# A change to a kernel

A Trainium2 kernel in raw Bass. Each change is traced through the code before it is run; then its result is given, and at the end why.

## The inputs

From the reference program:

~~~python
kernel_name = 'mk_vit_tower_cls_d1_tok_img1024_r4_911b40'
~~~

The reference program's inputs, by name, type and shape:

~~~text
x: float32 [32, 3, 256, 256]
cls_tok: float32 [1, 1, 256]
L0_tok_scharr: float32 [2, 1, 3, 3]
L0_attn_W1: float32 [256, 1024]
L0_attn_b1: float32 [1024]
L0_attn_W2: float32 [256, 256]
L0_attn_b2: float32 [256]
L0_attn_gamma: float32 [256]
L0_attn_beta: float32 [256]
L0_ffn_r1_w: float32 [128, 262]
L0_ffn_r1_b: float32 [128]
L0_ffn_r2_w: float32 [32, 128]
L0_ffn_w_up: float32 [32, 1024, 256]
L0_ffn_w_down: float32 [32, 256, 512]
L0_ffn_a_up: float32 [16, 256, 256]
L0_ffn_a_down: float32 [16, 256, 128]
~~~

## The kernel

This version passes the check below. Parts that the changes do not touch are left out, as marked.

~~~python
from contextlib import ExitStack
import numpy as np
import concourse.bass as bass
from concourse import mybir
P = 128
C3 = 3
D = 256
R = 256
S = R + 1
H = 16
DH = D // H
NE = 32
# ... lines 13 to 17 left out
SLOTS = 384
ROW = 259
LN_EPS = 1e-5
GRAY = (0.2989, 0.587, 0.114)
CAP_FACTOR = 1.25
OOB = 1 << 20
GW = 260
HB = 36
GSZ = GW * (R - 32 + HB)
GTOT = -(-2 * GSZ // P) * P
AW = R + 2
# ... lines 29 to 52 left out
def constants(nb):
    c = np.zeros((P, NC_), np.float32)
    p = np.arange(P)
    c[:, CI:CI + 128] = np.eye(128)
    for dy in range(3):
        for r in range(32):
            c[[HB * dx + r + dy for dx in range(3)], CSH + dy * 32 + r] = 1
# ... lines 60 to 74 left out
    c[:, CIE:CIE + 32] = np.arange(32) - 64
    c[:, CSB] = e * SLOTS - 1 - OOB
# ... lines 77 to 85 left out
    c[:, CEM:CEM + 96] = (nb * S + S + p)[:, None] + np.tile(np.arange(3) * P, NE)[None, :]
    c[:, CIO:CIO + 128] = np.arange(128)
# ... lines 88 to 95 left out
def build(nc, x, cls_rows, w1, b1uv, b1qk, w2, b2, gb, taps, r1w, r1s, r1m, r1b, r2w, wexp, consts, out,
          NB=32, CAP=321):
    f32, f32r, bf16, i32 = mybir.dt.float32, mybir.dt.float32r, mybir.dt.bfloat16, mybir.dt.int32
    ALU, ACT, AX = mybir.AluOpType, mybir.ActivationFunctionType, mybir.AxisListType
    NT = 2 * NB
    NTOK = NB * S
# ... lines 102 to 104 left out
    with ctx:
        names = set()
        def sb(name, shape, dt=f32):
            return ctx.enter_context(nc.sbuf_tensor(name, shape, dt))
        def sem(name):
            assert name not in names
            names.add(name)
            return ctx.enter_context(nc.semaphore(name))
        def dram(name, shape, dt=f32):
            return nc.dram_tensor(name, shape, dt, kind="Internal").ap()
        token_rows = dram("token_rows", [NTOK + SLOTS, ROW])
        pre_dram = dram("pre_dram", [NB, P, R])
        gray_dram = dram("gray_dram", [GTOT])
# ... lines 118 to 126 left out
        def s1(name, shape, dt=f32):
            return ph1.enter_context(nc.sbuf_tensor(name, shape, dt))
# ... lines 129 to 132 left out
        band = s1("band", [3 * HB, 2, 32])
# ... lines 134 to 138 left out
        cls_s = [s1(f"cls_s{i}", [64, R], f32r) for i in range(2)]
# ... lines 140 to 143 left out
        halo = [s1(f"halo{i}", [3 * HB, 8, R]) for i in range(2)]
# ... lines 145 to 152 left out
        sq = s1("sq", [P, 2, 2])
        ps_all = ctx.enter_context(nc.psum_tensor("ps_s", [P, 2, 2, 2, D], f32))
        ps_s = [ps_all[:, i] for i in range(2)]
        ps_av = [ctx.enter_context(nc.psum_tensor(f"ps_av{i}", [P, 512], f32)) for i in range(2)]
        ps_f = [ctx.enter_context(nc.psum_tensor(f"ps_f{i}", [P, 512], f32)) for i in range(2)]
        def wait(eng, s, value):
            if isinstance(value, int) and value <= 0:
                return
            eng.wait_ge(s, value)
        def mm3(o, lhs, rhs, first, last):
            lh, ll = lhs
            rh, rl = rhs
# ... lines 165 to 170 stand in the diff
        w2f = stage[:, 2048:2560].rearrange("p (k n) -> p k n", k=2)
        r1f = stage[:, 2560:2816].rearrange("p (k n) -> p k n", k=2)
        tapf = stage[0:3 * HB, 2816:2822]
        gbf = stage[:, 2834:2838]
        b2f = stage[:, 2840:3096]
        betaf = stage[:, 3096:3352].rearrange("p (k n) -> p k n", k=2)
        w2g = stage[:, 3352:3864].rearrange("p (k n) -> p k n", k=2)
        clsf = stage[:, 4248:4504]
        clsn = stage[:, 4504:4760]
        clst = stage[:, 4760:5016].rearrange("p (k n) -> p k n", k=2)
        qkcf = stage[:, 5016:5144].rearrange("p (m n) -> p m n", m=4)
        vcf = stage[:, 5656:6168]
        sccf = stage[:, 6168:6184]
        r1stf = stage[0:96, 6184:6312]
# ... lines 185 to 191 stand in the diff
                (cst[:, :], consts), (w1f, w1.rearrange("(k p) n -> p k n", p=P)), (w2f, w2.rearrange("(k p) n -> p k n", p=P)),
                (r1f, r1w.rearrange("(k p) n -> p k n", p=P)), (r1mf, r1m), (tapf, taps), (gbf, gb), (b2f, b2), (clsf, cls_rows),
                (b1uv_sb[:, :], b1uv), (b1qk_sb[:, :], b1qk), (r1b_c[:, :], r1b), (r2w_sb[:, :], r2w),
            ]
            @block.sync
# ... lines 197 to 210 stand in the diff
                nc.gpsimd.memset(r1stf, 0.0).then_inc(su_pool, 1)
                nc.gpsimd.memset(stw[:, :, :], 0.0)
                nc.gpsimd.memset(stats8[:, :, :], 0.0)
                nc.gpsimd.memset(n05[:, 0:2], -0.5)
                nc.gpsimd.memset(n05[:, 2:6], 0.5)
                nc.gpsimd.memset(cw[:, :, :], 0.0)
                nc.gpsimd.memset(vcf, 0.0).then_inc(su_pool, 1)
                pool.wait_ge(su_dve, 3)
                pool.wait_ge(su_pool, 2)
                nc.gpsimd.tensor_tensor(rs["z"][:, 0:1], ve["z"][:, 0:1], n05[:, 0:1], ALU.pow).then_inc(su_pool, 1)
            @block.vector
            def _(dve):
                tally = [0]
                def link(ins):
# ... lines 225 to 232 stand in the diff
                link(nc.vector.tensor_copy(w1s[:, 0, :, :], w1f))
                dve.wait_ge(su_pool, 3)
                link(nc.vector.tensor_scalar(clsn, clsf, mv["z"][:, 0, 0:1], rs["z"][:, 0:1], ALU.subtract, ALU.mult))
                for kt in range(2):
                    nc.vector.scalar_tensor_tensor(r1f[:, kt, :], r1mf, 1.0 / D, r1f[:, kt, :], ALU.mult, ALU.add)
# ... lines 238 to 243 stand in the diff
                nc.vector.tensor_tensor(w2s[:, 1, :, :], w2g, w2s[:, 0, :, :].bitcast(f32), ALU.subtract)
                for dy in range(3):
                    for f in range(2):
                        shift = cst[0:3 * HB, CSH + 32 * dy:CSH + 32 * dy + 32]
                        tap = tapf[:, f * 3 + dy:f * 3 + dy + 1]
                        if dy == 0:
                            last = nc.vector.tensor_scalar(band[:, f, :], shift, tap, None, ALU.mult)
                        else:
# ... lines 252 to 259 stand in the diff
                dve.wait_ge(su_act, 1)
                dve.wait_ge(su_pool, 2)
                for t in range(2):
                    nc.vector.memset(ps_av[t][:, :], 0.0)
                for a in range(2):
                    nc.vector.tensor_scalar(cw[:, a, :], cst[:, CMK:CMK + 32], qkcf[:, 2 + a, 0:1], None, ALU.mult)
                    nc.vector.tensor_scalar(cw[:, 2 + a, 0:8], cst[:, CQM:CQM + 8], qkcf[:, a, 0:1], None, ALU.mult)
                    nc.vector.tensor_scalar(bk4[:, 2 * a:2 * a + 2], b1qk_sb[:, 2:4], cst[:, CE2 + a:CE2 + a + 1], None, ALU.mult)
                link(nc.vector.tensor_tensor(
                    vcf[0:64, :].rearrange("p (e c x) -> p e c x", e=2, c=8)[:, :, :, 0:DH],
                    cst[0:64, CMV:CMV + 512].rearrange("p (e c x) -> p e c x", e=2, c=8)[:, :, :, 0:DH],
# ... lines 271 to 273 left out
                dve.wait_ge(r1s_loaded, 48)
                link(nc.vector.tensor_scalar(r1stf, r1stf, cst[0:96, CRS:CRS + 1], None, ALU.mult))
                link(nc.vector.tensor_copy(r1st[:, :], r1stf))
                nc.vector.scalar_tensor_tensor(r1st[:, :], r1st[:, :].bitcast(f32), cst[0:96, CM2:CM2 + 1], r1stf, ALU.mult, ALU.add)
                dve.wait_ge(su_act, 2)
                link(nc.vector.tensor_tensor(ccv[0:32, :].rearrange("p (h d) -> p h d", d=DH),
                                             uvc[0:32, 256:512].rearrange("p (h d) -> p h d", d=DH),
                                             sccf[0:32, :].unsqueeze(2).to_broadcast([32, H, DH]), ALU.mult))
            @block.tensor
            def _(pe):
                pe.wait_ge(su_dve, 5)
# ... lines 285 to 291 stand in the diff
                                                clst[:, kt, 0:32], start=kt == 0, stop=kt == 1)
                last.then_inc(su_pe, 1)
                for kt in range(2):
                    nc.tensor.matmul(ps_f[1][:, :], clst[:, kt, :], w1f[:, kt, 0:512], start=kt == 0, stop=kt == 1)
                for kt in range(2):
                    last = nc.tensor.matmul(ps_av[0][:, 0:256], betaf[:, kt, :], w2f[:, kt, :], start=kt == 0, stop=kt == 1)
                last.then_inc(su_pe, 1)
                pe.wait_ge(su_dve, 14)
                for a in range(2):
                    last = nc.tensor.matmul(ps_av[1][0:32, 8 * a:8 * a + 8], qkcf[:, a, :], cw[:, a, 0:8], start=True, stop=True)
# ... lines 302 to 318 stand in the diff
        h0b = [h0b_all[:, i] for i in range(4)]
        xn = s1("xn", [P, 2, D])
        xt = s1("xt", [P, 2, 2, D], f32r)
        q2 = [s1(f"q2{i}", [P, 2, D]) for i in range(2)]
        k2 = [s1(f"k2{i}", [P, 2, 2, D]) for i in range(2)]
        uv_all = s1("uv", [P, 2, 2, 512])
        uv = [uv_all[:, i] for i in range(2)]
        at = s1("at", [P, 4, 4, 2, AW])
        clf = s1("clf", [P, R])
        avs = s1("avs", [P, 4, AW])
        y = s1("y", [P, 2, D])
        z = s1("z", [P, 2, D])
        zt = s1("zt", [P, 2, 2, D], f32r)
        h2 = s1("h2", [P, 2, D])
        xf = s1("xf", [P, 2, D])
# ... lines 334 to 341 stand in the diff
        clt_ps, clt_out = sem("clt_ps"), sem("clt_out")
        cls_kept, avt_ps, y_done = (sem(n) for n in ("cls_kept", "avt_ps", "y_done"))
        stat_z, ve_z, rs_z, z_done, zt_ps, zt_hi, zt_done, w2_ps, h2_done, h2_out = (sem(n) for n in ("stat_z", "ve_z", "rs_z", "z_done", "zt_ps", "zt_hi", "zt_done", "w2_ps", "h2_done", "h2_out"))
        stat_h, ve_h, rs_h, xf_done, xf_out, axf_done = (sem(n) for n in ("stat_h", "ve_h", "rs_h", "xf_done", "xf_out", "axf_done"))
        ratio_a, ratio, sq_root, mins, st_raw, st_hi, st_done, st_ps, xft_ps, xft_hi, xft_done, stt_done, r1_ps, pre_done = (sem(n) for n in ("ratio_a", "ratio", "sq_root", "mins", "st_raw", "st_hi", "st_done", "st_ps", "xft_ps", "xft_hi", "xft_done", "stt_done", "r1_ps", "pre_done"))
        pre_out = sem("pre_out")
# ... lines 348 to 353 stand in the diff
        UNITS = ["B0", "A0", "E", "D0", "D1", "G0", "B1", "D2", "A1", "D3", "B2", "B3", "B4", "D4"]
        LAG = {"E": 0, "G": -2, "D": -1, "B": 1, "A": 2}
        READ = {"B0": (xt_done, 1, 1), "E": (cls_act, 1, 1), "D0": (y_done, 2, 1), "D1": (y_done, 2, 2),
                "A0": (abs_done, 2, 1), "G0": (pre_done, 1, 1), "B1": (qk_act, 2, 1), "D2": (zt_done, 1, 1),
                "B2": (qk_act, 2, 2), "A1": (abs_done, 2, 2), "D3": (h2_done, 1, 1),
                "B3": (uv_sum, 2, 1), "B4": (uv_sum, 2, 2), "D4": (xft_done, 1, 1)}
        def bank_free(pe, n, unit):
            k = UNITS.index(unit) - 2
            for _ in range(14):
                step, u = (n, UNITS[k]) if k >= 0 else (n - 1, UNITS[k + 14])
                m = step + LAG[u[0]]
                if has(m):
                    s, per, ev = READ[u]
                    pe.wait_ge(s, m * per + ev)
                    return
                k -= 2
                if k < -14:
                    return
        def bank(unit):
            return ps_f[UNITS.index(unit) % 2]
        images = ExitStack()
        block = images.enter_context(nc.Block())
        @block.tensor
# ... lines 377 to 383 stand in the diff
                        last = nc.tensor.matmul(bank(unit)[32 * j:32 * j + 32, 256 * f:256 * f + 256], band[:, f, :],
                                                halo[r % 2][:, 4 * hf + j, :], start=True, stop=True)
                last.then_inc(conv_done, 1)
            def transposes(n, unit, src, ready, value, done):
                pe.wait_ge(ready, value)
                bank_free(pe, n, unit)
                for hf in range(2):
                    for kt in range(2):
                        last = nc.tensor.transpose(bank(unit)[:, kt * 256 + hf * 128:kt * 256 + hf * 128 + 128],
                                                   src[:, hf, kt * 128:kt * 128 + 128], ident)
                last.then_inc(done, 1)
# ... lines 395 to 412 left out
            def cls_scores(n, r, m):
                bank_free(pe, n, "E")
                for a in range(2):
                    nc.tensor.matmul(bank("E")[32 * a:32 * a + 32, 0:R], cw[:, a, :], q2[r % 2][:, a, :], start=True, stop=True)
                for e in range(2):
                    for a in range(2):
                        last = nc.tensor.matmul(bank("E")[64 + 32 * a:96 + 32 * a, 0:R], cw[:, 2 + a, :], k2[r % 2][:, e, a, :],
# ... lines 420 to 436 left out
            def weighted(n, r, m, t):
# ... lines 438 to 444 left out
                for kt in range(2):
                    for j in range(4):
                        h = 8 * a + 2 * j + e
                        last = nc.tensor.matmul(o[32 * j:32 * j + 16, 0:R + 1], uv[r % 2][:, kt, 256 + h * 16:256 + h * 16 + 16],
                                                at[:, t, j, kt, 0:R + 1], start=kt == 0, stop=kt == 1)
# ... lines 450 to 537 left out
        def _(act):
            def body(n, r):
                a, b, c, d, e, gm = n + 2, n + 1, n, n - 1, n - 2, n + 3
                def silu_scores(t):
                    act.wait_ge(scores, 4 * c + t + 1)
                    wait(act, av_ps, 4 * (c - 1) + t + 1)
                    for i in range(2):
                        nc.scalar.activation(at[:, t, 2 * i:2 * i + 2, :, 0:R].rearrange("p j k q -> p (j k) q"),
                                             ps_s[i][:, :, :, :].rearrange("p j k q -> p (j k) q"), ACT.Silu).then_inc(attn, 1)
                def abs_edges(hf):
                    act.wait_ge(conv_done, 2 * a + hf + 1)
                    wait(act, h0_done, 2 * a + hf - 1)
                    nc.scalar.activation(edge[:, hf, :, :].rearrange("p f q -> p (f q)"), bank(("A0", "A1")[hf])[:, :], ACT.Abs).then_inc(abs_done, 1)
# ... lines 551 to 556 left out
                def silu_k():
                    act.wait_ge(qk_ps, 2 * b + 2)
                    for t in range(2):
                        for par in range(2):
                            last = nc.scalar.activation(k2[(r + 1) % 2][:, par, t, :], bank("B2")[:, 256 * t:256 * t + 256], ACT.Silu,
                                                        bias=bk4[:, 2 * par + t:2 * par + t + 1], scale=cst[:, CE2 + par:CE2 + par + 1])
# ... lines 563 to 568 left out
                def av_copy(t):
# ... lines 570 to 573 left out
                    nc.scalar.activation(avs[:, t, 0:R + 1], ps_av[t % 2][:, 0:R + 1], ACT.Copy).then_inc(av_out, 1)
                def turned_hi(dst, unit, ready, read, free, m, done):
                    act.wait_ge(ready, m + 1)
                    wait(act, read, free)
                    nc.scalar.activation(dst[:, 0, :, :].rearrange("p k t -> p (k t)"), bank(unit)[:, :], ACT.Copy).then_inc(done, 1)
# ... lines 579 to 584 left out
                if has(c):
                    act.wait_ge(cls_ps, c + 1)
                    wait(act, clt_ps, c)
                    wait(act, cls_ready, c)
                    wait(act, avt_ps, 2 * (c - 1))
                    nc.scalar.activation(clf[:, :], bank("E")[:, 0:R], ACT.Silu)
                    nc.scalar.activation(cls_s[r % 2][:, :], bank("E")[0:64, 0:R], ACT.Silu).then_inc(cls_act, 1)
                    silu_scores(1)
                    act.wait_ge(clt_ps, c + 1)
                    wait(act, av_ps, 4 * c)
                    nc.scalar.activation(at[:, :, :, :, R].rearrange("p (e a) j k -> p e a (j k)", a=2),
                                         ps_av[1][:, 320:448].rearrange("p (a e x) -> p e a x", a=2, e=8)[:, 0:2, :, :], ACT.Copy).then_inc(clt_out, 1)
                if has(e):
# ... lines 598 to 608 stand in the diff
                    act.wait_ge(r1_ps, e + 1)
                    wait(act, pre_out, 16 * e)
                    nc.scalar.activation(pre[:, :], bank("G0")[:, 0:256], ACT.Copy).then_inc(pre_done, 1)
                if has(c):
                    av_copy(0)
                if has(d):
                    turned_hi(zt, "D2", zt_ps, w2_ps, d, d, zt_hi)
                if has(c):
                    silu_scores(2)
                if has(a):
                    abs_edges(1)
                if has(c):
# ... lines 621 to 640 left out
        def _(dve):
# ... lines 642 to 659 left out
            def body(n, r):
                a, b, c, d, e, gm = n + 2, n + 1, n, n - 1, n - 2, n + 3
                def edges(hf):
                    dve.wait_ge(abs_done, 2 * a + hf + 1)
                    if hf == 0:
                        wait(dve, h0b_done, a)
                    nc.vector.tensor_tensor(h0[:, hf, :], edge[:, hf, 0, :], edge[:, hf, 1, :], ALU.add).then_inc(h0_done, 1)
# ... lines 667 to 681 left out
                if has(c):
                    dve.wait_ge(cls_act, c + 1)
                    nc.vector.scalar_tensor_tensor(cls_s[r % 2][:, :], cls_s[r % 2][:, :].bitcast(f32), cst[0:64, CLC:CLC + 1], clf[0:64, :],
                                                   ALU.mult, ALU.add).then_inc(cls_ready, 1)
                if has(d):
                    gated(0)
                    gated(1)
                if has(e):
                    dve.wait_ge(st_hi, e + 1)
                    nc.vector.scalar_tensor_tensor(stt[:, :], stt[:, :].bitcast(f32), cst[0:96, CM3:CM3 + 1], bank("G0")[0:96, 256:512],
                                                   ALU.mult, ALU.add).then_inc(stt_done, 1)
# ... lines 693 to 710 stand in the diff
                    dve.wait_ge(h0b_done, d + 1)
                    wait(dve, h2_out, 32 * d)
                    nc.vector.tensor_tensor(h2[:, :, :], bank("D3")[:, :].rearrange("p (a q) -> p a q", a=2), h0b[(r - 1) % 4][:, :, :],
                                            ALU.add).then_inc(h2_done, 1)
                    dve.wait_ge(h2_done, d + 1)
                    norm_stats(h2, "h", bnh, stat_h, ve_h, LN_EPS, d)
                if has(a):
                    edges(1)
                    dve.wait_ge(h0_done, 2 * a + 2)
                    norm_stats(h0, "a", bna, stat_a, ve_a, LN_EPS, a)
                if has(d):
# ... lines 722 to 737 left out
                if has(d):
# ... lines 739 to 745 left out
                    nc.vector.tensor_scalar(stats8[:, :, 1], sq[:, :, 1], (float(D) / (D - 1)) ** 0.5, None, ALU.mult)
                    nc.vector.tensor_scalar(stats8[:, :, 4], sq[:, :, 1], float(D) ** 0.5, None, ALU.mult).then_inc(st_raw, 1)
# ... lines 748 to 751 left out
                if has(c):
                    dve.wait_ge(av_out, 4 * c + 4)
                    mine = clsav[:, :, c] if isinstance(c, int) else clsav[:, :, bass.ds(c, 1)].rearrange("p t o -> p (t o)")
                    nc.vector.tensor_copy(mine, avs[:, :, R]).then_inc(cls_kept, 1)
            steps(dve, body)
        @block.gpsimd
        def _(pool):
# ... lines 759 to 761 left out
            def body(n, r):
# ... lines 763 to 772 left out
                if has(a):
                    pool.wait_ge(h0_done, 2 * a + 2)
                    wait(pool, h2_done, a - 3)
                    nc.gpsimd.tensor_tensor(h0b[(r + 2) % 4][:, :, :], h0[:, :, :],
                                            bias2[:, :].unsqueeze(1).to_broadcast([P, 2, D]), ALU.add).then_inc(h0b_done, 1)
                if has(d):
                    wait(pool, st_raw, d)
                    pool.wait_ge(rs_h, d + 1)
                    nc.gpsimd.tensor_tensor(sq[:, :, 0], mv["h"][:, :, 1], rs["h"][:, :], ALU.mult).then_inc(ratio_a, 1)
                    pool.wait_ge(ratio_a, d + 1)
                    nc.gpsimd.tensor_tensor(sq[:, :, 1], sq[:, :, 0], rs["h"][:, :], ALU.mult).then_inc(ratio, 1)
                    pool.wait_ge(ratio, d + 1)
                    nc.gpsimd.tensor_tensor(sq[:, :, 1], sq[:, :, 1], n05[:, 2:4], ALU.pow).then_inc(sq_root, 1)
# ... lines 786 to 815 stand in the diff
                        sp.dma_start(out[bass.ds(d * S + 1 + 128 * hf, 128), :], h2[:, hf, :]).then_inc(h2_out, 16)
                    sp.wait_ge(xf_done, d + 1)
                    for hf in range(2):
                        sp.dma_start(token_rows[bass.ds(d * S + 1 + 128 * hf, 128), 0:D], xf[:, hf, :]).then_inc(xf_out, 16)
            steps(sp, body)
            sp.wait_ge(h2_out, 32 * NB)
            sp.wait_ge(xf_out, 32 * NB)
            sp.wait_ge(pre_out, 16 * NB)
        images.close()
        def chain(eng, s):
            tally = [0]
            def link(ins, value=None):
                tally[0] += 1
                assert value is None or value == tally[0], (value, tally[0])
                ins.then_inc(s, 1)
                eng.wait_ge(s, tally[0])
# ... lines 832 to 837 left out
        hid_load = [sem(f"hid_load{c}") for c in range(4)]
        hid_act = sem("hid_act")
# ... lines 840 to 843 left out
        cls_load, ct_dve, ct_pe, ct_pool, ct_act, cls_var, cls_out = (sem(n) for n in ("cls_load", "ct_dve", "ct_pe", "ct_pool", "ct_act", "cls_var", "cls_out"))
        B = slice(0, NB)
        clsr = h0[:, 0, :]
        by_image = token_rows[0:NTOK, :].rearrange("(b s) w -> b s w", s=S)
        Z_, ZT_, VH_, XF_, SQ_, ST_, XT_, PRE_ = 6, 8, 11, 12, 16, 20, 23, 24
        @block.sync
        def _(sp):
            sp.dma_start(h0[:, 1, :], cls_rows).then_inc(cls_load, 16)
            for c in range(4):
                sp.dma_start(hid[c][:, 0:TI * P].rearrange("p (m t) -> p m t", t=R),
                             pre_dram[c * JN:(c + 1) * JN].rearrange("m p t -> p m t")).then_inc(hid_load[c], 16)
            sp.wait_ge(ct_dve, VH_)
            sp.dma_start(out[0:NTOK, :].rearrange("(b s) w -> b s w", s=S)[:, 0, :], h2[B, 0, :]).then_inc(cls_out, 16)
# ... lines 857 to 860 left out
        def _(dve):
# ... lines 862 to 878 left out
            zps = ps_f[0][:, 0:256].rearrange("p (k t) -> p k t", k=2)
# ... lines 880 to 882 left out
            link(nc.vector.tensor_tensor(h2[B, 0, :], ps_f[1][B, 0:256], clsr[B, :], ALU.add))
# ... lines 884 to 891 left out
            nc.vector.tensor_scalar(sq[B, 0, 0:1], mv["x"][B, 0, 1:2], float(D) / (D - 1), None, ALU.mult)
# ... lines 893 to 898 left out
            link(nc.vector.tensor_scalar(stats8[B, 0, 4:5], sq[B, 0, 1:2], float(D) ** 0.5, None, ALU.mult))
# ... lines 900 to 909 left out
            link(nc.vector.tensor_copy(pre_cls[:, :], ps_f[1][:, 256:384]), PRE_)
# ... lines 911 to 934 left out
        def _(pe):
# ... lines 936 to 944 left out
            for kt in range(2):
                last = nc.tensor.transpose(ps_f[0][:, 128 * kt:128 * kt + 128], z[:, 0, kt * 128:kt * 128 + 128], ident)
# ... lines 947 to 949 left out
            for kt in range(2):
                last = mm3(ps_f[1][:, 0:256], (zt[:, 0, kt, 0:128], zt[:, 1, kt, 0:128]), (w2s[:, 0, kt, :], w2s[:, 1, kt, :]), kt == 0, kt == 1)
# ... lines 952 to 954 left out
            for kt in range(2):
                last = nc.tensor.transpose(ps_f[0][:, 128 * kt:128 * kt + 128], xf[:, 0, kt * 128:kt * 128 + 128], ident)
# ... lines 957 to 961 left out
            for kt in range(2):
                mm3(ps_f[1][:, 256:384], (r1ws[:, 0, kt, :], r1ws[:, 1, kt, :]), (xft[:, 0, kt, 0:128], xft[:, 1, kt, 0:128]), kt == 0, False)
            nc.tensor.matmul(ps_f[1][:, 256:384], r1st[:, :], stt[:, 0:128], start=False, stop=True).then_inc(ct_pe, 1)
# ... lines 965 to 975 left out
        up_load = [sem("up_load0"), sem("up_load1")]
        down_load = [sem("down_load0"), sem("down_load1")]
        router = ExitStack()
        def s2(name, shape, dt=f32):
            return router.enter_context(nc.sbuf_tensor(name, shape, dt))
# ... lines 981 to 988 left out
        def region(at_, shape, dt=f32):
            n = int(np.prod(shape[1:])) // (2 if dt == bf16 else 1)
# ... lines 991 to 1048 left out
        banks = [ps_av[0], ps_av[1], ps_f[0], ps_f[1]]
# ... lines 1050 to 1061 left out
        rt_dve, d_ready, gap_ready, exp_done, gap_done, meta_ready, score_ready, clsk_ready = (sem(n) for n in (
            "rt_dve", "d_ready", "gap_ready", "exp_done", "gap_done", "meta_ready", "score_ready", "clsk_ready"))
        se_ps, secls_ps, se_act, se_ready, cand_set, counted, signs, totals, cut_set = (sem(n) for n in (
            "se_ps", "secls_ps", "se_act", "se_ready", "cand_set", "counted", "signs", "totals", "cut_set"))
        sign_done, x_act, x_dve, sum_ps, off_step, off_set, v_ready, kept_ready, vt_ps, vcls_ps = (sem(n) for n in (
            "sign_done", "x_act", "x_dve", "sum_ps", "off_step", "off_set", "v_ready", "kept_ready", "vt_ps", "vcls_ps"))
        hot_hi, hip_done, hot_done, inv_ps, meta_out = (sem(n) for n in ("hot_hi", "hip_done", "hot_done", "inv_ps", "meta_out"))
# ... lines 1069 to 1081 left out
        def _(act):
# ... lines 1083 to 1087 left out
            for b in range(2, 4):
                last = nc.scalar.activation(se[:, 2 * b:2 * b + 2, 1:S], banks[b][:, :].rearrange("p (j s) -> p j s", j=2), ACT.Copy)
            last.then_inc(se_act, 1)
            act.wait_ge(se_ready, 1)
            for b in range(BITS - 1):
                act.wait_ge(cand_set, b + 1)
                with nc.allow_low_precision(reason="whole numbers below 2048"):
                    nc.scalar.activation(junk_a, score_a, ACT.Sign, bias=cand[:, 0:1].bitcast(f32), scale=-1.0,
                                         accum_out=tally2[:, 1:2]).then_inc(signs, 1)
            act.wait_ge(cut_set, 1)
            nc.scalar.activation(weighed[:, SCV:CH], score_e[:, SCV:CH], ACT.Sign, bias=cutf[:, 0:1], scale=-1.0).then_inc(sign_done, 1)
            act.wait_ge(sign_done, 1)
            nc.scalar.activation(cand_x[:, SCV:CH], weighed[:, SCV:CH], ACT.Relu, bias=one_c[:, 0:1], scale=-float(LEV - 1),
                                 accum_out=cnt_a[:, 1:2]).then_inc(x_act, 1)
            act.wait_ge(sum_ps, 1)
            nc.scalar.activation(above_n[:, 0:1], ps_s[1][:, 0, 0, 3:4], ACT.Identity, bias=big_c[:, 0:1], scale=1.0 / LEV).then_inc(off_step, 1)
# ... lines 1104 to 1107 left out
            for k in range(2):
                act.wait_ge(hot_hi, k + 1)
                for hf in range(2):
                    o, i = (t[:, 0:NT, 0:H3].rearrange("p (j f c) h -> p f j c h", f=2, c=4)[:, hf] for t in (hi_pt[k], at_hi[k]))
                    nc.scalar.activation(o, i, ACT.Copy, scale=cst[:, CP1 + hf:CP1 + hf + 1])
                nc.scalar.activation(hi_pt[k][:, NT, 0:H3], at_hi[k][:, NT, :], ACT.Copy, scale=0.0).then_inc(hip_done, 1)
        @block.tensor
        def _(pe):
# ... lines 1116 to 1146 left out
            for k in range(2):
                pe.wait_ge(hip_done, k + 1)
                for i, (q0, q1) in enumerate(pieces):
                    pe.wait_ge(hot_done, len(pieces) * k + i + 1)
                    for q in range(q0, q1):
                        last = nc.tensor.matmul(ps_f[0][:, 0:2 * H3], at_lo[k][:, q, :], hi_pt[k][:, q, :],
# ... lines 1153 to 1155 left out
        def _(dve):
            tally = {}
            def link(ins, s=rt_dve):
                tally[s] = tally.get(s, 0) + 1
                ins.then_inc(s, 1)
                dve.wait_ge(s, tally[s])
# ... lines 1162 to 1214 left out
            for b in range(BITS):
# ... lines 1216 to 1223 left out
                if last_b:
                    link(nc.vector.tensor_scalar(takei[:, :], ps_s[1][:, 0, 0, 0:1], float(CAP), 1.0, ALU.is_ge, ALU.mult))
                else:
                    link(nc.vector.tensor_scalar(takef[:, :], ps_s[1][:, 0, 0, 0:1], 2.0, ps_s[1][:, 0, 0, 1:2], ALU.mult, ALU.is_ge))
                if b < 22:
                    link(nc.vector.scalar_tensor_tensor(cand[:, :], takef[:, :], float(bit), base[:, :], ALU.mult, ALU.add), cand_set)
                else:
                    if not last_b:
                        link(nc.vector.tensor_scalar(takei[:, :], takef[:, :], float(bit), None, ALU.mult))
                    link(nc.vector.tensor_tensor(to[0][:, :], base[:, :], takei[:, :], ALU.bitwise_or), to[1])
            link(nc.vector.tensor_scalar(cutf[:, :], cut[:, :].bitcast(f32), TINY, None, ALU.max), cut_set)
            link(nc.vector.tensor_scalar(cand_x[:, 0:SCV], score_e[:, 0:SCV], cutf[:, 0:1], float(LEV - 1), ALU.is_gt, ALU.mult))
# ... lines 1236 to 1264 left out
            link(nc.vector.scalar_tensor_tensor(slot_i[:, :, :], slot1[:, :, :], float(CAP), slot1[:, :, :], ALU.is_le, ALU.mult))
# ... lines 1266 to 1280 left out
            nc.vector.tensor_scalar(vacant[:, :], ps_f[0][:, H3:2 * H3], 0.0, None, ALU.is_equal)
            link(nc.vector.tensor_scalar(source[:, :], ps_f[0][:, H3:2 * H3], float(S), -float(S), ALU.mult, ALU.add))
            nc.vector.tensor_tensor(vacant[:, :], vacant[:, :], cst[:, CEM:CEM + H3], ALU.mult)
            link(nc.vector.tensor_tensor(source[:, :], source[:, :], ps_f[0][:, 0:H3], ALU.add))
            link(nc.vector.tensor_tensor(slot_token[:, :], source[:, :], vacant[:, :], ALU.add))
            link(nc.vector.memset(slot_token[0:1, 0:H3:3], NTOK))
# ... lines 1287 to 1292 left out
        def s3(name, shape, dt=f32):
            return experts.enter_context(nc.sbuf_tensor(name, shape, dt))
# ... lines 1295 to 1305 left out
        xe_load = [sem("xe_load0"), sem("xe_load1")]
        w_hi_up, w_hi_dn, w_lo_up, w_lo_dn, xet_ps, xet_hi, xet_done = (sem(n) for n in ("w_hi_up", "w_hi_dn", "w_lo_up", "w_lo_dn", "xet_ps", "xet_hi", "xet_done"))
        up_ps, gate_act, h_done, h_hi, h_lo, down_ps, ye_done = (sem(n) for n in ("up_ps", "gate_act", "h_done", "h_hi", "h_lo", "down_ps", "ye_done"))
        w_part, w_ready, added, tail_clear = (sem(n) for n in ("w_part", "w_ready", "added", "tail_clear"))
# ... lines 1310 to 1313 left out
        def there(m):
            return not isinstance(m, int) or 0 <= m < NE
# ... lines 1316 to 1325 left out
        def load_count(m, r, per):
            return (m // 2 + 1) * per if isinstance(m, int) else (m + (2 - r)) * (per // 2)
        @block.sync
        def _(sp):
            def load_up(m, r):
                if there(m):
                    if isinstance(m, int) and m == 2:
                        sp.wait_ge(xe_load[0], 16 * ST)
                    wait(sp, w_lo_up, UPP * (m - 1))
                    sp.dma_start(raw[r][:, 0:WDN], wexp[bass.ds(m, 1), :, 0:WDN].rearrange("o p w -> (o p) w")).then_inc(up_load[r], 16)
            def load_down(m, r):
                if there(m):
                    wait(sp, w_lo_dn, DNP * (m - 1))
                    sp.dma_start(raw[r][:, WDN:WCOL], wexp[bass.ds(m, 1), :, WDN:WCOL].rearrange("o p w -> (o p) w")).then_inc(down_load[r], 16)
            def body(n, r):
                if not isinstance(n, int) or n >= 0:
# ... lines 1342 to 1345 left out
        def _(pe):
# ... lines 1347 to 1395 left out
            def turn(m, r):
# ... lines 1397 to 1400 left out
                for kt in range(2):
                    for st, (s0, w) in enumerate(slot_tiles):
                        last = nc.tensor.transpose(ps_f[kt][:, s0:s0 + w], xe[r][0:w, st, kt * 128:kt * 128 + 128], ident[0:w, 0:w])
                    last.then_inc(xet_ps, 1)
            def body(n, r):
# ... lines 1406 to 1408 left out
                if isinstance(n, int) and n == NE:
# ... lines 1410 to 1423 left out
        def _(act):
# ... lines 1425 to 1429 left out
            def split_up(m, r, k, first=False):
                if not there(m) or isinstance(m, int) and m < 2 and not first:
# ... lines 1432 to 1436 left out
                nc.scalar.activation(whi[r][:, lo:hi], raw[r][:, lo:hi], ACT.Copy).then_inc(w_hi_up, 1)
            def split_down(m, r, k):
# ... lines 1439 to 1444 left out
                nc.scalar.activation(whi[r][:, lo:hi], raw[r][:, lo:hi], ACT.Copy).then_inc(w_hi_dn, 1)
            def weigh(m, r, st):
# ... lines 1447 to 1453 left out
                nc.scalar.activation(ye[r][0:w, st, :], ps_av[(ST * r + st) % 2][0:w, 0:D], ACT.Copy,
                                     scale=weight[r][0:w, st:st + 1]).then_inc(ye_done, 1)
            def turned_hi(m, r):
# ... lines 1457 to 1459 left out
                for kt in range(2):
                    act.wait_ge(xet_ps, 2 * m + kt + 1)
                    nc.scalar.activation(xet[r][:, 0, kt, :], ps_f[kt][:, 0:CW], ACT.Copy).then_inc(xet_hi, 1)
            def body(n, r):
                if isinstance(n, int) and n == -1:
# ... lines 1465 to 1492 left out
        def _(dve):
# ... lines 1494 to 1517 left out
            def row_weight(m, r):
                dve.wait_ge(xe_load[r], load_count(m, r, 16 * ST))
                wait(dve, ye_done, ST * (m - 1))
                mine = cst[:, CIO + m:CIO + m + 1] if isinstance(m, int) else cst[:, bass.ds(m + CIO, 1)]
# ... lines 1522 to 1525 left out
            def turned_lo(m, r):
                if not there(m):
                    return
                for kt in range(2):
                    dve.wait_ge(xet_hi, 2 * m + kt + 1)
                    last = nc.vector.tensor_tensor(xet[r][:, 1, kt, :], ps_f[kt][:, 0:CW], xet[r][:, 0, kt, :].bitcast(f32), ALU.subtract)
                last.then_inc(xet_done, 1)
            def up_lo(m, r, k, first=False):
                if there(m) and (first or not isinstance(m, int) or m >= 2):
# ... lines 1535 to 1538 left out
            def body(n, r):
                if isinstance(n, int) and n == -1:
# ... lines 1541 to 1567 left out
        def _(pool):
            last_row = pool.to_reg(NTOK + SLOTS - 1)
            def gather(m):
# ... lines 1571 to 1575 left out
                for st, (s0, w) in enumerate(slot_tiles):
                    nc.gpsimd.indirect_dma_start(
                        out=xe[r][0:w, st, :], out_offset=None, in_=token_rows,
                        in_offset=bass.IndirectOffsetOnAxis(ap=slot_token[0:w, 3 * m + st:3 * m + st + 1], axis=0),
# ... lines 1580 to 1586 left out
            for m in range(NE):
                gather(m + 2)
                wait(pool, added, 16 * ST * m)
                for st, (s0, w) in enumerate(slot_tiles):
                    pool.wait_ge(ye_done, ST * m + st + 1)
                    nc.gpsimd.indirect_dma_start(
                        out=out, out_offset=bass.IndirectOffsetOnAxis(ap=slot_token[0:w, 3 * m + st:3 * m + st + 1], axis=0),
# ... lines 1594 to 1599 left out
def layouts(x, cls_tok, scharr, W1, b1, W2, b2, gamma, beta, r1_w, r1_b, r2_w, w_up, w_down, a_up, a_down):
    def spread(t):
        return np.broadcast_to(t.reshape(1, -1), (P, t.size))
# ... lines 1603 to 1605 left out
    def two(t):
        return np.repeat(t, NE // NG, 0)
    arrays = dict(
# ... lines 1609 to 1613 left out
        gb=np.concatenate([gamma.reshape(2, P).T, beta.reshape(2, P).T], 1),
        taps=np.repeat(scharr.reshape(2, 3, 3).transpose(2, 0, 1).reshape(3, 6), HB, 0), r1w=r1_w.T[0:D], r1s=r1_w.T[D:], r1m=spread(r1_w.T[D]), r1b=r1_b.reshape(HID, 1), r2w=r2_w.T,
        wexp=np.concatenate([k_tiles(w_up), two(k_tiles(a_up)), k_tiles(w_down), two(k_tiles(a_down))], 2),
        consts=constants(x.shape[0]))
    return {k: np.ascontiguousarray(v) for k, v in arrays.items()}
def kernel(x, cls_tok, L0_tok_scharr, L0_attn_W1, L0_attn_b1, L0_attn_W2, L0_attn_b2, L0_attn_gamma, L0_attn_beta,
# ... lines 1620 to 1624 left out
    laid = layouts(*[np.asarray(t) for t in given])
# ... lines 1626 to 1631 left out
    args.append(nc.dram_tensor("out_rows", [nb * S + SLOTS, D], mybir.dt.float32, kind="ExternalOutput").ap())
# ... lines 1633 to 1635 left out
~~~

## The check

Each version is built for the chip and then run in the instruction-level simulator with its race detector on. The run must end, and the outputs must be finite and agree with the reference within bounds. A version can fail by a data race, a semaphore race, a deadlock, NaN or inf, wrong values, a read of memory that it has not written, or a refusal by the build. The simulator fills memory that was never written with NaN and refuses most reads of bytes that still belong to an earlier tile.

## Change 1, to the kernel above

~~~diff
--- before.py
+++ after.py
@@ -165,6 +165,37 @@
             nc.tensor.matmul(o, lh, rh, start=first, stop=False)
             nc.tensor.matmul(o, ll, rh, start=False, stop=False)
             return nc.tensor.matmul(o, lh, rl, start=False, stop=last)
+        xb = s1("xb", [P, 2, C3, D])
+        g = s1("g", [P, 2, D])
+        x_loaded, gray_a, gray_sum, gray_out = (sem(n) for n in ("x_loaded", "gray_a", "gray_sum", "gray_out"))
+        halo_loaded = [sem(f"halo_loaded{i}") for i in range(2)]
+        AHEAD = 2
+        def load_x(sp, m):
+            wait(sp, gray_sum, 2 * m)
+            for hf in range(2):
+                sp.dma_start(xb[:, hf, :, :], x[bass.ds(m, 1), :, hf * 128:hf * 128 + 128, :].rearrange(
+                    "o c p w -> p (o c) w")).then_inc(x_loaded, 16)
+        def store_gray(sp, m):
+            sp.wait_ge(gray_sum, 2 * m + 2)
+            sp.dma_start(bass.AP(gray_dram.tensor, (m % 2) * GSZ + GW + 1, [[GW, P], [P * GW, 2], [1, R]]), g[:, :, :]).then_inc(gray_out, 16)
+        def load_halo(sp, m):
+            sp.wait_ge(gray_out, 16 * (m + 1))
+            for dx in range(3):
+                sp.dma_start(halo[m % 2][HB * dx:HB * dx + HB, :, :],
+                             bass.AP(gray_dram.tensor, (m % 2) * GSZ + dx, [[GW, HB], [32 * GW, 8], [1, R]])).then_inc(halo_loaded[m % 2], 16)
+        def gray_red(act, m):
+            act.wait_ge(x_loaded, 32 * (m + 1))
+            wait(act, gray_out, 16 * m)
+            nc.scalar.activation(g[:, :, :], xb[:, :, 0, :], mybir.ActivationFunctionType.Copy,
+                                 scale=float(np.float32(GRAY[0]) / 2)).then_inc(gray_a, 1)
+        def gray_green(dve, m):
+            dve.wait_ge(gray_a, m + 1)
+            nc.vector.scalar_tensor_tensor(g[:, :, :], xb[:, :, 1, :], float(np.float32(GRAY[1]) / 2), g[:, :, :],
+                                           ALU.mult, ALU.add).then_inc(gray_sum, 1)
+        def gray_blue(dve, m):
+            dve.wait_ge(gray_sum, 2 * m + 1)
+            nc.vector.scalar_tensor_tensor(g[:, :, :], xb[:, :, 2, :], float(np.float32(GRAY[2]) / 2), g[:, :, :],
+                                           ALU.mult, ALU.add).then_inc(gray_sum, 1)
         staging = ExitStack()
         stage = staging.enter_context(nc.sbuf_tensor("stage", [P, 6440], f32))
         w1f = stage[:, 0:2048].rearrange("p (k n) -> p k n", k=2)
@@ -185,7 +216,7 @@
         r1mf = stage[:, 6312:6440]
         zeros = staging.enter_context(nc.sbuf_tensor("zeros", [P, GTOT // P], f32))
         fill = zeros[:, 0:3 * ROW].rearrange("p (n w) -> p n w", w=ROW)
-        loaded, r1s_loaded, filled = sem("loaded"), sem("r1s_loaded"), sem("filled")
+        loaded, r1s_loaded, zeroed, filled, zero_set = (sem(n) for n in ("loaded", "r1s_loaded", "zeroed", "filled", "zero_set"))
         su_dve, su_act, su_pool, su_pe = sem("su_dve"), sem("su_act"), sem("su_pool"), sem("su_pe")
         with nc.Block() as block:
             loads = [
@@ -197,14 +228,22 @@
             def _(sp):
                 for o, i in loads:
                     sp.dma_start(o, i).then_inc(loaded, 16)
-                sp.wait_ge(su_dve, 3)
-                sp.dma_start(token_rows[NTOK:NTOK + SLOTS, :].rearrange("(n p) w -> p n w", p=P), fill[:, :, :]).then_inc(filled, 16)
-                sp.dma_start(out[NTOK:NTOK + SLOTS, :].rearrange("(n p) w -> p n w", p=P), fill[:, :, 0:D]).then_inc(filled, 16)
-                sp.dma_start(gray_dram.rearrange("(p n) -> p n", p=P), zeros[:, :]).then_inc(filled, 16)
-                sp.wait_ge(filled, 48)
+                load_x(sp, 0)
+                sp.wait_ge(zero_set, 1)
+                sp.dma_start(gray_dram.rearrange("(p n) -> p n", p=P), zeros[:, :]).then_inc(zeroed, 16)
                 sp.wait_ge(su_pool, 1)
                 for c in range(3):
                     sp.dma_start(r1stf[32 * c:32 * c + 6, :], r1s).then_inc(r1s_loaded, 16)
+                sp.wait_ge(zeroed, 16)
+                store_gray(sp, 0)
+                load_x(sp, 1)
+                load_halo(sp, 0)
+                sp.dma_start(token_rows[NTOK:NTOK + SLOTS, :].rearrange("(n p) w -> p n w", p=P), fill[:, :, :]).then_inc(filled, 16)
+                sp.dma_start(out[NTOK:NTOK + SLOTS, :].rearrange("(n p) w -> p n w", p=P), fill[:, :, 0:D]).then_inc(filled, 16)
+                store_gray(sp, 1)
+                load_x(sp, 2)
+                load_halo(sp, 1)
+                sp.wait_ge(filled, 32)
                 sp.wait_ge(r1s_loaded, 48)
             @block.gpsimd
             def _(pool):
@@ -225,8 +264,8 @@
                     tally[0] += 1
                     ins.then_inc(su_dve, 1)
                     dve.wait_ge(su_dve, tally[0])
+                nc.vector.memset(zeros[:, :], 0.0).then_inc(zero_set, 1)
                 dve.wait_ge(loaded, 16 * len(loads))
-                nc.vector.memset(zeros[:, :], 0.0)
                 link(nc.vector.bn_stats(bn["z"][:, 0, :], clsf))
                 link(nc.vector.bn_aggr(mv["z"][:, 0, :], bn["z"][:, 0, :]))
                 link(nc.vector.tensor_scalar(ve["z"][:, 0:1], mv["z"][:, 0, 1:2], LN_EPS, None, ALU.add))
@@ -238,6 +277,10 @@
                     nc.vector.tensor_scalar(betaf[:, kt, :], ident, 0.0, gbf[:, 2 + kt:3 + kt], ALU.mult, ALU.add)
                     last = nc.vector.tensor_scalar(w2g[:, kt, :], w2f[:, kt, :], gbf[:, kt:kt + 1], None, ALU.mult)
                 link(last)
+                dve.wait_ge(su_pe, 1)
+                link(nc.vector.tensor_copy(clst, ps_f[0][:, 0:256].rearrange("p (k n) -> p k n", k=2)))
+                gray_green(dve, 0)
+                gray_blue(dve, 0)
                 nc.vector.tensor_copy(w2s[:, 0, :, :], w2g)
                 link(nc.vector.tensor_copy(r1ws[:, 0, :, :], r1f))
                 nc.vector.tensor_tensor(w1s[:, 1, :, :], w1f, w1s[:, 0, :, :].bitcast(f32), ALU.subtract)
@@ -252,8 +295,8 @@
                             last = nc.vector.scalar_tensor_tensor(band[:, f, :], shift, tap, band[:, f, :], ALU.mult, ALU.add)
                     link(last)
                 link(nc.vector.tensor_tensor(r1ws[:, 1, :, :], r1f, r1ws[:, 0, :, :].bitcast(f32), ALU.subtract))
-                dve.wait_ge(su_pe, 1)
-                link(nc.vector.tensor_copy(clst, ps_f[0][:, 0:256].rearrange("p (k n) -> p k n", k=2)))
+                gray_green(dve, 1)
+                gray_blue(dve, 1)
                 dve.wait_ge(su_pe, 3)
                 nc.vector.tensor_tensor(uvp[:, 0, :], ps_f[1][:, :], b1uv_sb[:, :], ALU.add)
                 link(nc.vector.tensor_tensor(bias2[:, :], ps_av[0][:, 0:256], b2f, ALU.add))
@@ -285,7 +328,7 @@
                 for kt in range(2):
                     last = nc.tensor.transpose(ps_f[0][:, 128 * kt:128 * kt + 128], clsn[:, 128 * kt:128 * kt + 128], ident)
                 last.then_inc(su_pe, 1)
-                pe.wait_ge(su_dve, 12)
+                pe.wait_ge(su_dve, 7)
                 for m in range(4):
                     for kt in range(2):
                         last = nc.tensor.matmul(ps_s[0][:, 0, 0, 32 * m:32 * m + 32], w1f[:, kt, 512 + 128 * m:640 + 128 * m],
@@ -302,17 +345,17 @@
                 last.then_inc(su_pe, 1)
             @block.scalar
             def _(act):
+                gray_red(act, 0)
                 act.wait_ge(su_pe, 2)
                 act.wait_ge(loaded, 16 * len(loads))
                 for m in range(4):
                     nc.scalar.activation(qkcf[:, m, :], ps_s[0][:, 0, 0, 32 * m:32 * m + 32], ACT.Silu, bias=b1qk_sb[:, m:m + 1])
+                gray_red(act, 1)
                 act.wait_ge(su_dve, 13)
                 nc.scalar.activation(uvc[:, :], uvp[:, 0, :], ACT.Silu).then_inc(su_act, 1)
                 act.wait_ge(su_pe, 4)
                 nc.scalar.activation(sccf[0:32, :], ps_av[1][0:32, 0:16], ACT.Silu).then_inc(su_act, 1)
         staging.close()
-        xb = s1("xb", [P, 2, C3, D])
-        g = s1("g", [P, 2, D])
         edge = s1("edge", [P, 2, 2, D])
         h0 = s1("h0", [P, 2, D])
         h0b_all = s1("h0b", [P, 4, 2, D])
@@ -334,8 +377,7 @@
         axf = s1("axf", [P, 2, D])
         xft = s1("xft", [P, 2, 2, D], f32r)
         pre = s1("pre", [P, R])
-        x_loaded, gray_a, gray_sum, gray_out = (sem(n) for n in ("x_loaded", "gray_a", "gray_sum", "gray_out"))
-        halo_loaded, conv_done, abs_done, h0_done, h0b_done = (sem(n) for n in ("halo_loaded", "conv_done", "abs_done", "h0_done", "h0b_done"))
+        conv_done, abs_done, h0_done, h0b_done = (sem(n) for n in ("conv_done", "abs_done", "h0_done", "h0b_done"))
         stat_a, ve_a, rs_a, xn_done, xt_ps, xt_hi, xt_done = (sem(n) for n in ("stat_a", "ve_a", "rs_a", "xn_done", "xt_ps", "xt_hi", "xt_done"))
         qk_ps, qk_act, uv_ps, uv_sum, uv_act = (sem(n) for n in ("qk_ps", "qk_act", "uv_ps", "uv_sum", "uv_act"))
         cls_ps, cls_act, cls_ready, scores, attn, av_ps, av_out = (sem(n) for n in ("cls_ps", "cls_act", "cls_ready", "scores", "attn", "av_ps", "av_out"))
@@ -348,6 +390,8 @@
         bna, bnz, bnh = (sem(n) for n in ("bna", "bnz", "bnh"))
         def has(m):
             return not isinstance(m, int) or 0 <= m < NB
+        def grayed(m):
+            return has(m) and m >= AHEAD
         def steps(eng, body):
             for n in range(-3, NB + 2):
                 body(n, n % 4)
@@ -377,7 +421,7 @@
         def _(pe):
             def conv(n, r, m, hf, unit):
                 if hf == 0:
-                    pe.wait_ge(halo_loaded, 48 * (m + 1))
+                    pe.wait_ge(halo_loaded[m % 2], 48 * (m // 2 + 1))
                 bank_free(pe, n, unit)
                 for f in range(2):
                     for j in range(4):
@@ -598,11 +642,8 @@
                     act.wait_ge(st_ps, e + 1)
                     wait(act, r1_ps, e)
                     nc.scalar.activation(stt[:, :], bank("G0")[0:96, 256:512], ACT.Copy).then_inc(st_hi, 1)
-                if has(gm):
-                    act.wait_ge(x_loaded, 32 * (gm + 1))
-                    wait(act, gray_out, 16 * gm)
-                    nc.scalar.activation(g[:, :, :], xb[:, :, 0, :], ACT.Copy,
-                                         scale=float(np.float32(GRAY[0]) / 2)).then_inc(gray_a, 1)
+                if grayed(gm):
+                    gray_red(act, gm)
                 if has(b):
                     silu_q()
                 if has(e):
@@ -693,18 +734,14 @@
                 if has(d):
                     dve.wait_ge(y_done, 2 * d + 2)
                     norm_stats(y, "z", bnz, stat_z, ve_z, LN_EPS * S * S, d)
-                if has(gm):
-                    dve.wait_ge(gray_a, gm + 1)
-                    nc.vector.scalar_tensor_tensor(g[:, :, :], xb[:, :, 1, :], float(np.float32(GRAY[1]) / 2), g[:, :, :],
-                                                   ALU.mult, ALU.add).then_inc(gray_sum, 1)
+                if grayed(gm):
+                    gray_green(dve, gm)
                 if has(d):
                     dve.wait_ge(rs_z, d + 1)
                     wait(dve, zt_ps, d)
                     normalise(z, y, "z", z_done)
-                if has(gm):
-                    dve.wait_ge(gray_sum, 2 * gm + 1)
-                    nc.vector.scalar_tensor_tensor(g[:, :, :], xb[:, :, 2, :], float(np.float32(GRAY[2]) / 2), g[:, :, :],
-                                                   ALU.mult, ALU.add).then_inc(gray_sum, 1)
+                if grayed(gm):
+                    gray_blue(dve, gm)
                 if has(d):
                     turned_lo(zt, bank("D2")[:, :], zt_hi, d, zt_done)
                     dve.wait_ge(w2_ps, d + 1)
@@ -786,30 +823,17 @@
             steps(pool, body)
         @block.sync
         def _(sp):
-            def load_x(m):
-                wait(sp, gray_sum, 2 * m)
-                for hf in range(2):
-                    sp.dma_start(xb[:, hf, :, :], x[bass.ds(m, 1), :, hf * 128:hf * 128 + 128, :].rearrange(
-                        "o c p w -> p (o c) w")).then_inc(x_loaded, 16)
             def body(n, r):
                 a, b, c, d, e, gm = n + 2, n + 1, n, n - 1, n - 2, n + 3
-                if isinstance(n, int) and n == -3:
-                    load_x(0)
-                if has(gm):
-                    ring = (r + 3) % 2
-                    sp.wait_ge(gray_sum, 2 * gm + 2)
-                    sp.dma_start(bass.AP(gray_dram.tensor, ring * GSZ + GW + 1, [[GW, P], [P * GW, 2], [1, R]]), g[:, :, :]).then_inc(gray_out, 16)
-                nx = n + 4
-                if has(nx) and (not isinstance(nx, int) or nx > 0):
-                    load_x(nx)
+                if grayed(gm):
+                    store_gray(sp, gm)
+                if grayed(gm + 1) and gm + 1 > AHEAD:
+                    load_x(sp, gm + 1)
                 if has(e):
                     sp.wait_ge(pre_done, e + 1)
                     sp.dma_start(pre_dram[bass.ds(e, 1), :, :].rearrange("o p t -> (o p) t"), pre[:, :]).then_inc(pre_out, 16)
-                if has(gm):
-                    sp.wait_ge(gray_out, 16 * (gm + 1))
-                    for dx in range(3):
-                        sp.dma_start(halo[(r + 3) % 2][HB * dx:HB * dx + HB, :, :],
-                                     bass.AP(gray_dram.tensor, ring * GSZ + dx, [[GW, HB], [32 * GW, 8], [1, R]])).then_inc(halo_loaded, 16)
+                if grayed(gm):
+                    load_halo(sp, gm)
                 if has(d):
                     sp.wait_ge(h2_done, d + 1)
                     for hf in range(2):
~~~

### Trace

1. Hunks in order.
 - Helpers: `xb` and `g` are allocated earlier. New or moved semaphores are `x_loaded`, `gray_a`, `gray_sum`, `gray_out` and a two-element list `halo_loaded`. Functions cover load, store, halo, red, green and blue.
 - Setup semaphores gain `zeroed` and `zero_set`.
 - Sync setup: loads for images 0, 1, 2, gray stores and halos for 0 and 1; the fills are reordered, and `filled` is now waited at 32.
 - Vector setup: the `zeros` memset is first; the `clst` copy moves up; gray 0 and 1 are added.
 - Tensor setup: the `su_dve` wait goes from 12 to 7.
 - Scalar setup: `gray_red(0)` and `gray_red(1)`.
 - Old allocations and semaphores are dropped, and `grayed` is added.
 - The conv wait becomes per parity.
 - Main scalar, vector and sync bodies use the helpers for images from 2 on.

2. Count of `su_dve`. The links are bn_stats 1, bn_aggr 2, ve 3, w1s copy 4, clsn 5, the `w2g` link 6. After the change, `clst` is 7, `r1ws[:, 0]` is 8, the three band links are 9, 10, 11, `r1ws[:, 1]` is 12, and `bias2` is 13. Before, `clst` was 12 and `bias2` also 13. So `act.wait_ge(su_dve, 13)` and `pe.wait_ge(su_dve, 14)` keep their meaning, and `pe.wait_ge(su_dve, 7)` names the `clst` copy exactly.

3. Does the tensor engine, released at 7 rather than 12, read something written between 8 and 12? Its operands are `w1f`, `clst`, `betaf`, `w2f`. `betaf` precedes link 6 in order on the vector engine, and `w1f`, `w2f` come from `loaded`. Links 8 to 12 write `w2s`, `r1ws`, `w1s`, `band`, none of which it reads. Its PSUM targets are `ps_s[0]`, `ps_f[1]` and `ps_av[0]`; the vector copy out of `ps_f[0]` has completed at 7. The vector read of `ps_f[1]` still follows `dve.wait_ge(su_pe, 3)`. No bank is shared at once.

4. Same-engine reads on the vector engine. The Trainium skill says a same-engine read after a write is not safe without a semaphore. `w2s[:, 0]` copies `w2g`, covered by link 6. `w2s[:, 1]` reads `w2s[:, 0]`, covered by link 8. `w1s[:, 1]` reads `w1s[:, 0]`, link 4. `r1ws[:, 1]` needs 8. `gray_green` writes `g` and `gray_blue` reads it behind `dve.wait_ge(gray_sum, 2 * m + 1)`, which is 1 for image 0 and 3 for image 1. The moved `clst` link was not the sole cover of any of these.

5. Deadlock in setup? Image 0: scalar waits `x_loaded` 32, which `load_x(sp, 0)` supplies without a wait, and makes `gray_a` 1. Vector reaches green 0 after `su_pe` 1, which needs only `su_dve` 5. The pool needs `su_dve` 3 and vector 4 and 5 need `su_pool` 3; that chain is unaffected by gray. `gray_sum` becomes 2.
 Sync passes `zero_set` 1, `su_pool` 1, `zeroed` 16, then stores gray 0 and issues `load_x(sp, 1)`. Scalar waits `su_pe` 2 (available after `su_dve` 7), writes `qkcf`, and enters `gray_red(1)`: `x_loaded` 64, `gray_out` 16, both from sync with no dependence on later scalar work. Vector green 1 waits `gray_a` 2, then blue makes `gray_sum` 4. Only then does vector wait `su_pe` 3, already reachable; scalar waits `su_dve` 13 right after `gray_red(1)`. Sync continues with store 1 and `load_x(sp, 2)`. No cycle closes.

6. Buffers `xb` and `g`. `load_x(1)` waits `gray_sum` 2, so red, green and blue of image 0 have read `xb`. `gray_red(1)` overwrites `g` after `gray_out` 16, the full completion of the store. `load_x(2)` waits 4. In the main loop `gray_red(2)` waits `x_loaded` 96 and `gray_out` 32. Totals continue: three loads give exactly 96.

7. Semaphore races. Could `load_x(1)` help satisfy the wait for 32? It is issued after `gray_sum` 2, which follows that wait. The same holds for 64 and 96. For `gray_out`, store 1 waits `gray_sum` 4, which follows the scalar wait for 16; sync's own `load_halo(0)` wait of 16 precedes it in order. `filled` has two increments and is waited at their full sum. `zeroed` has a single one.

8. Halos loaded ahead: images 0 and 1 are both issued before any conv waits. With a single semaphore, 48 could be a mix, but `halo_loaded[m % 2]` separates them. Image 0 waits [0] at 48, image 1 [1] at 48, image 2 [0] at 96, image 31 [1] at 48*16 = 768. Sixteen loads of odd images supply 768. Can `load_halo(2)` begin before conv 0 is finished? It needs `gray_sum` 6, from scalar `gray_red(2)` at step n=-1. That follows scalar step -2, where `abs_edges(1)` waits `conv_done` 2. So conv 0 has passed its wait and read `halo[0]`. For a middle image 17, red is at step 14, after step 13's `abs_edges(1)` with a=15: also ordered. Buffer parity: conv has r=n%4 and a=n+2, so `halo[r % 2]` equals `halo[m % 2]`.

9. DRAM overlap in `gray_dram`. GSZ = 260*260 = 67600; GTOT = 135296. Halo 0 reads at most (35+224)*260+257 = 67597; store 1 starts at 67861. Disjoint. Halo 1 ends at 135197, inside GTOT. The zero fill precedes store 0 through `zeroed`, so border cells are written. Store 2 reuses slot 0 only after conv 0, which waited for halo 0, so that read has ended.

10. Main-loop coverage. `steps` runs n from -3 to NB+1 in plain integers. At n=-3 and -2, gm is 0 and 1 and all three engines skip. At n=-1, gm=2: store 2, then `load_x` 3. At gm=30, `load_x` 31; at gm=31, 32 fails `has`. No load of image 2 is repeated, since gm+1 = 2 fails `> AHEAD`. Every image is processed once.

11. `zeros` and `stage` lifetime. DMAs reading `zeros` are the gray clear (`zeroed`) and two fills (`filled` 32), all waited on before the block ends. In flight past it may be `load_x(2)` and `load_halo(1)`, whose targets `xb` and `halo[1]` lie outside staging. `fill` needs 777 of 1057 columns, and sync passed `zero_set` before all its reads. `xb` and `g` add 8192 bytes to the setup peak, but the main phase allocates far more than the 30 KB of staging.

12. Build legality. Each gray instruction keeps its old operands and engine. `halo` exists before the helpers, `ALU` is defined in `build`, and the activation enum is named in full. Names stay unique because the old tuple lines are removed; three semaphores are added and the visible total stays below the 256 on the core, of which some are reserved. Left-out lines might use `halo_loaded` elsewhere; none printed does.

13. Weighing: the riskiest new access is the early pair of halo loads against the conv reads and the later reuse. It is closed by `pe.wait_ge(halo_loaded[m % 2], 48 * (m // 2 + 1))` together with scalar's `conv_done` wait ahead of `gray_red`. The next risk, the tensor wait of 7, matches the recount. The forecast is a pass.

Verdict before the run: it passes the check (chance of passing: 88 in 100).

### Result

The version passed the check.

## Why change 1 passed

A near version failed with a semaphore race:

~~~text
SemaphoreRace: PE (I-243) waits for semaphore $104 halo_loaded >= 48, which can be met by SP (I-80) (incremented it to 16), SP (I-81) (incremented it to 32), SP (I-82) (incremented it to 48) and also by SP (I-91) (incremented it to 64), SP (I-92) (incremented it to 80), SP (I-93) (incremented it to 96): on hardware the wait may pass after either.
~~~

From that version to this one:

~~~diff
--- before.py
+++ after.py
@@ -168,5 +168,6 @@
         xb = s1("xb", [P, 2, C3, D])
         g = s1("g", [P, 2, D])
-        x_loaded, gray_a, gray_sum, gray_out, halo_loaded = (sem(n) for n in ("x_loaded", "gray_a", "gray_sum", "gray_out", "halo_loaded"))
+        x_loaded, gray_a, gray_sum, gray_out = (sem(n) for n in ("x_loaded", "gray_a", "gray_sum", "gray_out"))
+        halo_loaded = [sem(f"halo_loaded{i}") for i in range(2)]
         AHEAD = 2
         def load_x(sp, m):
@@ -182,5 +183,5 @@
             for dx in range(3):
                 sp.dma_start(halo[m % 2][HB * dx:HB * dx + HB, :, :],
-                             bass.AP(gray_dram.tensor, (m % 2) * GSZ + dx, [[GW, HB], [32 * GW, 8], [1, R]])).then_inc(halo_loaded, 16)
+                             bass.AP(gray_dram.tensor, (m % 2) * GSZ + dx, [[GW, HB], [32 * GW, 8], [1, R]])).then_inc(halo_loaded[m % 2], 16)
         def gray_red(act, m):
             act.wait_ge(x_loaded, 32 * (m + 1))
@@ -421,5 +422,5 @@
             def conv(n, r, m, hf, unit):
                 if hf == 0:
-                    pe.wait_ge(halo_loaded, 48 * (m + 1))
+                    pe.wait_ge(halo_loaded[m % 2], 48 * (m // 2 + 1))
                 bank_free(pe, n, unit)
                 for f in range(2):
~~~

The change starts gray and halo work for images 0 and 1 during setup, so `load_halo(sp, 0)` and `load_halo(sp, 1)` are both issued before any convolution waits. That is the place most easily broken. `conv`'s wait must prove the three DMAs of its own image.

The near version used one `halo_loaded`. Its message shows PE waiting for 48 while I-80 to I-82 and I-91 to I-93 could all supply increments. The deciding rule is in the message, and the Trainium skill's DMA page agrees: DMAs in flight together that are waited for separately need their own semaphores, because early completions of the later one can fill the count.

Here `.then_inc(halo_loaded[m % 2], 16)` and `pe.wait_ge(halo_loaded[m % 2], 48 * (m // 2 + 1))` give images 0 and 1 separate counts. The next increments of `halo_loaded[0]` belong to image 2. They need `gray_out` 48, hence `gray_sum` 6, hence `gray_red(act, 2)` at n = -1. On the scalar queue that follows `abs_edges(1)` of n = -2, which waits for `conv_done` 2. Conv 0 has then passed its wait and read `halo[0]`.

In the earlier kernel, images 0 and 1 were gray-converted in consecutive main steps. A scalar wait on `conv_done` before the second likely kept one semaphore sound; the head of the scalar body, where `abs_edges(0)` would be called, is left out.

The trace in hindsight. The forecast was right. Step 8 decided it: it asked whether 48 could be a mix, found the parity split, and ordered the next use of each semaphore through `conv_done`.

Step 5 has a false detail: "vector 4 and 5 need `su_pool` 3". Link 4, the `w1s` copy, stands before `dve.wait_ge(su_pool, 3)`; only link 5, `clsn`, follows it. The absence of a cycle is unaffected.

Recounting confirms `clst` as link 7, halo 0 ending at 67597, 768 for image 31, and three added semaphores. The clean run settles for the simulator the doubt about the tensor wait of 7 and the early loads. The chip was not run. Step 12 rested partly on unseen lines for other uses of `halo_loaded`.

To carry over. When a prefetch is moved ahead of its consumer's loop, check whether two DMA groups can now be in flight on one counting semaphore before the first wait on it. If each buffer gets its own semaphore, trace that the buffer's next group starts only after the previous wait has passed, or after the increments that wait counts have all been made.
